# A change to a kernel

A Trainium2 kernel in raw Bass for eight cores. Each change is traced through the code before it is run; then its result is given, and at the end why.

## The inputs

From the reference program:

~~~python
kernel_name = 'mk_seq_postln_d1_jaxref_1024_42eae8'
~~~

The reference program's inputs, by name, type and shape, before any split over the cores:

~~~text
L0_attn_x: float32 [4, 4096, 1024]
L0_attn_W1_q: float32 [2048, 64]
L0_attn_W2_q: float32 [2048, 64]
L0_attn_W1_k: float32 [1024, 64]
L0_attn_W2_k: float32 [1024, 64]
L0_attn_W_v: float32 [1024, 1024]
L0_attn_b_v: float32 [1024]
L0_attn_W_o: float32 [1024, 1024]
L0_attn_b_o: float32 [1024]
L0_ffn_w_router: float32 [1024, 8]
L0_ffn_w_gate: float32 [8, 1024, 1408]
L0_ffn_w_up: float32 [8, 1024, 1408]
L0_ffn_w_down: float32 [8, 1408, 1024]
~~~

## The kernel

This version passes the check below. Parts that the changes do not touch are left out, as marked.

~~~python
from contextlib import ExitStack
import numpy as np
import ml_dtypes
import concourse.bass as bass
import concourse.mybir as mybir
from concourse.bass_utils import run_bass_kernel_spmd
F32 = mybir.dt.float32
I32 = mybir.dt.int32
U16 = mybir.dt.uint16
U32 = mybir.dt.uint32
BF16 = mybir.dt.bfloat16
AF = mybir.ActivationFunctionType
ALU = mybir.AluOpType
AX = mybir.AxisListType
B, T, D, H, DH, C6 = 4, 4096, 1024, 16, 64, 6
NKT = 32
NSLOT = 16
NG = 4
HFF = 1408
NE = 8
NHC = 11
CAP = 576
HALF = CAP // 2
SLOT_TILES = [(0, 128), (128, 128), (256, 128), (384, 128), (512, 64)]
SLOT_ROWS = NE * CAP
GU = NHC * 2 * 8 * 128
WD = NHC * D
BIG = GU + WD + 8 * NSLOT * 128
ROW = D + 8
NOWHERE = 8192.0
SCALE = float(6.0 ** -0.5)
JSIGN = [1.0, -1.0, 1.0, 1.0, -1.0, 1.0]
TILES_A = [0, 3, 4, 7, 8, 11, 12, 15, 16, 19, 20, 23, 24, 27, 28, 31]
TILES_B = [1, 2, 5, 6, 9, 10, 13, 14, 17, 18, 21, 22, 25, 26, 29, 30]
def parts(g, s):
    if s < 8 * g + 2:
        return [(s, 0, 0)]
    if s < 8 * g + 4:
        return [(s, 128, 128), (s + 4, 384, 0)]
    return [(s, 256, 0), (s + 1, 256, 256)]
def nsteps(g):
    return 8 * g + 5
def build_program():
    nc = bass.Bass("TRN2", target_bir_lowering=False)
    xt_h = nc.dram_tensor("x_t", [128, NSLOT, 8, 257], F32, kind="ExternalInput").ap()
    xq_h = nc.dram_tensor("xq", [NSLOT * 128, D], F32, kind="ExternalInput").ap()
    masks_h = nc.dram_tensor("masks", [128, NG, 8, 128], BF16, kind="ExternalInput").ap()
    ident_h = nc.dram_tensor("ident_hbm", [128, 128], F32, kind="ExternalInput").ap()
    wkq_h = nc.dram_tensor("w_kq", [128, 8, 384], F32, kind="ExternalInput").ap()
    wv_h = nc.dram_tensor("W_v", [128, 8, D], F32, kind="ExternalInput").ap()
    bvt_h = nc.dram_tensor("b_v_t", [128, 8, 128], F32, kind="ExternalInput").ap()
    signs_h = nc.dram_tensor("signs", [128, H // 2], F32, kind="ExternalInput").ap()
    wo_h = nc.dram_tensor("W_o", [D, D], F32, kind="ExternalInput").ap()
    bob_h = nc.dram_tensor("b_o_b", [128, D], F32, kind="ExternalInput").ap()
    wr_h = nc.dram_tensor("w_router", [D, NE], F32, kind="ExternalInput").ap()
    wgu_h = nc.dram_tensor("w_gate_up", [NE, 128, NHC, 2, 8, 128], F32, kind="ExternalInput").ap()
    wd_h = nc.dram_tensor("w_down", [NE, 128, NHC, D], F32, kind="ExternalInput").ap()
    tri_h = nc.dram_tensor("tri", [128, 256], BF16, kind="ExternalInput").ap()
    slot0_h = nc.dram_tensor("slot0", [128, NE], F32, kind="ExternalInput").ap()
    xs_h = nc.dram_tensor("x_slots", [SLOT_ROWS, ROW], U16, kind="Internal").ap()
    xr_h = nc.dram_tensor("x_rows", [NSLOT * 128, D], BF16, kind="Internal").ap()
    own_h = nc.dram_tensor("own_slot", [128, 5 * NE], F32, kind="ExternalInput").ap()
    tok_h = nc.dram_tensor("own_token", [128, NSLOT], F32, kind="ExternalInput").ap()
    out_h = nc.dram_tensor("out_q", [NSLOT * 128, D], F32, kind="ExternalOutput").ap()
    with ExitStack() as st0:
        sb = lambda *a: st0.enter_context(nc.sbuf_tensor(*a))
        sem = lambda n: st0.enter_context(nc.semaphore(n))
# ... lines 68 to 85 left out
        with ExitStack() as st1:
            sb1 = lambda *a: st1.enter_context(nc.sbuf_tensor(*a))
            Vb = big[:, 0:NKT * H // 2 * 3 * DH].rearrange("p (k h n) -> p k h n", k=NKT, h=H // 2)
            masks = sb1("masks_sb", [128, NG, 8, 128], BF16)
            wo_sb = sb1("wo_sb", [128, 8, D], BF16)
# ... lines 91 to 93 left out
            JLKT = sb1("JLKT", [128, NKT * 128], BF16)
            LQT = sb1("LQT", [128, NSLOT * 128], BF16)
            with ExitStack() as stA:
                phase_a(nc, stA, sem, xt_h, ident_h, wkq_h, wv_h, wr_h, tri_h, slot0_h, own_h, tok_h, signs_h, masks_h, wo_h, bob_h, bvt_h,
                        xs_h, ident, rtr_f, rtr, epsb, tri, slot0, own_slot, tok, signs, masks, wo_sb, bob, bvt, Vb, JLKT, LQT)
            with ExitStack() as stB:
                phase_b(nc, stB, sem, xq_h, masks, wo_sb, bob, bvt, attnT, signs, ident, xr_h, comb_t,
                        rtr, epsb, tri, slot0, tok, slots, most, xs_h, Vb, JLKT, LQT, moved, wgu_h, wd_h, big, wgu, wd0, gu_in, wd_in)
        fullest = nc.values_load(most[0:1, 0:1])
        with nc.If(fullest <= CAP):
            with ExitStack() as stS:
                routed_experts(nc, stS, sem, wgu_h, wd_h, out_h, xs_h, xr_h, ident, own_slot, epsb, moved, big, wgu, wd0, gu_in, wd_in)
        with nc.Else():
            with ExitStack() as stD:
                dense_experts(nc, stD, sem, wgu_h, wd_h, out_h, xr_h, ident, comb_t, epsb, moved, big, wgu, wd0, gu_in, wd_in)
    return nc
def phase_a(nc, st, sem, xt_h, ident_h, wkq_h, wv_h, wr_h, tri_h, slot0_h, own_h, tok_h, signs_h, masks_h, wo_h, bob_h, bvt_h,
            xs_h, ident, rtr_f, rtr, epsb, tri, slot0, own_slot, tok, signs, masks, wo_sb, bob, bvt, Vb, JLKT, LQT):
    sb = lambda *a: st.enter_context(nc.sbuf_tensor(*a))
    ps = lambda *a: st.enter_context(nc.psum_tensor(*a))
# ... lines 114 to 145 left out
    def v_room(kt):
        return Vb[:, kt].rearrange("p q (i d) -> p q i d", i=3)[:, :, 0:3:2, :]
    with nc.Block() as blk:
        @blk.gpsimd
        def _(g):
            def load_x(j):
                if j >= 3:
                    g.wait_ge(other, j - 2)
                g.dma_start(out=xt[j % 3][:], in_=xt_h[:, j]).then_inc(x_in[j % 3], 16)
            load_x(0)
            for c in range(4):
                part = slice(2 * c, 2 * c + 2)
                g.dma_start(out=wv[:, part, :], in_=wv_h[:, part, :]).then_inc(weights[c], 16)
                g.dma_start(out=wkq[:, part, :], in_=wkq_h[:, part, :]).then_inc(weights[c], 16)
            load_x(1)
            load_x(2)
            g.dma_start(out=ident[:], in_=ident_h).then_inc(ready, 16)
            g.dma_start(out=rtr_f[:], in_=wr_h.rearrange("(dc p) n -> p dc n", p=128)).then_inc(ready, 16)
            g.dma_start(out=tri[:], in_=tri_h).then_inc(ready, 16)
            g.dma_start(out=slot0[:], in_=slot0_h).then_inc(ready, 16)
            g.dma_start(out=signs[:], in_=signs_h).then_inc(ready, 16)
            g.dma_start(out=own_slot[:], in_=own_h).then_inc(ready, 16)
            g.dma_start(out=tok[:], in_=tok_h).then_inc(ready, 16)
            for j in range(3, NSLOT):
                load_x(j)
                if j == 4:
                    g.dma_start(out=masks[:], in_=masks_h).then_inc(late, 16)
                if 5 <= j < 9:
                    part = slice(2 * (j - 5), 2 * (j - 4))
                    g.dma_start(out=wo_sb[:, part, :],
                                in_=wo_h.rearrange("(dc p) n -> p dc n", p=128)[:, part, :]).then_inc(late, 16)
                if j == 9:
                    g.dma_start(out=bob[:], in_=bob_h).then_inc(late, 16)
                if j == 10:
                    g.dma_start(out=bvt, in_=bvt_h).then_inc(late, 16)
            g.wait_ge(ready, 16 * 7)
            g.wait_ge(late, 16 * 7)
        @blk.sync
        def _(sy):
            sy.wait_ge(zeros, 1)
            for n in range(SLOT_ROWS // 128):
                if n % 4 == 0:
                    sy.wait_ge(other, 5 + n // 4)
                sy.dma_start(out=xs_h[n * 128:(n + 1) * 128, :], in_=zrow[:].bitcast(U16)).then_inc(cleared, 16)
            sy.wait_ge(cleared, 16 * (SLOT_ROWS // 128))
        @blk.tensor
        def _(te):
            def project(j):
                x = xt[j % 3]
                k = pKQ[j % 2]
                te.wait_ge(x_in[j % 3], 16 * (j // 3 + 1))
                if j >= 1:
                    te.wait_ge(v_own, j)
                if j >= 2:
                    te.wait_ge(kq_out, j - 1)
                for dc in range(8):
                    if j == 0 and dc % 2 == 0:
                        te.wait_ge(weights[dc // 2], 32)
                    for nb in range(2):
                        te.matmul(pV[0][:, nb * 512:(nb + 1) * 512], x[:, dc, 1:129], wv[:, dc, nb * 512:(nb + 1) * 512],
                                  start=(dc == 0), stop=(dc == 7))
                    te.matmul(k[:, 0:256], x[:, dc, 1:129], wkq[:, dc, 0:256], start=(dc == 0), stop=False)
                for dc in range(8):
                    ins = te.matmul(k[:, 128:256], x[:, dc, 0:128], wkq[:, dc, 256:384], start=False, stop=(dc == 7))
                ins.then_inc(own, 1)
                if j >= 1:
                    te.wait_ge(v_other, j)
                for dc in range(8):
                    te.matmul(k[:, 256:384], x[:, dc, 129:257], wkq[:, dc, 0:128], start=(dc == 0), stop=(dc == 7))
                    for nb in range(2):
                        ins = te.matmul(pV[1][:, nb * 512:(nb + 1) * 512], x[:, dc, 129:257], wv[:, dc, nb * 512:(nb + 1) * 512],
                                        start=(dc == 0), stop=(dc == 7))
                ins.then_inc(other, 1)
            def turn(j):
                te.wait_ge(scaled, j + 1)
                if j:
                    te.wait_ge(heads_done, j)
                for t in range(3):
                    ins = te.transpose(pL[:, t, :], lsc[j % 2][:, 2 * t:2 * t + 2, :].rearrange("p a b -> p (a b)"), ident[:])
                ins.then_inc(turned, 1)
            for j in range(NSLOT):
                project(j)
                if j == 2:
                    te.wait_ge(ready, 16 * 7)
                if j >= 2:
                    turn(j - 2)
            turn(NSLOT - 2)
            turn(NSLOT - 1)
        @blk.vector
        def _(v):
# ... lines 236 to 276 left out
            v.memset(lsc[1][:], 0.0)
            v.memset(Vb[:, :, :, DH:2 * DH], 1.0)
            v.drain()
            for j in range(NSLOT):
# ... lines 281 to 291 left out
        def _(s):
            def take_kq(j):
                s.wait_ge(other, j + 1)
                if j:
                    s.wait_ge(outered, j)
                s.copy(kq[:], pKQ[j % 2][:].rearrange("p (n w i) -> p n w i", w=2, i=4))
                s.drain().then_inc(kq_out, 1)
            def take_own(j):
                s.wait_ge(own, j + 1)
                s.copy(v_room(2 * j), pV[0][:].rearrange("p (q i d) -> p q i d", i=2, d=DH))
                s.drain().then_inc(v_own, 1)
            def norm(j):
                s.wait_ge(squared, j + 1)
                if j >= 2:
                    s.wait_ge(scaled, j - 1)
                s.activation(rln[:], ssq[j % 2][:], AF.Ln)
                s.drain()
                s.activation(rnrm[j % 2][:], rln[:], AF.Exp, bias=0.0, scale=-0.5)
                s.drain().then_inc(normed, 1)
            def take_heads(j):
                s.wait_ge(turned, j + 1)
                s.copy(JLKT[:, 2 * j * 128:(2 * j + 1) * 128], pL[:, 0, :])
                s.copy(JLKT[:, (2 * j + 1) * 128:(2 * j + 2) * 128], pL[:, 2, :])
                s.copy(LQT[:, j * 128:(j + 1) * 128], pL[:, 1, :])
                s.drain().then_inc(heads_done, 1)
            for j in range(NSLOT):
                take_own(j)
                take_kq(j)
                norm(j)
                if j >= 2:
                    take_heads(j - 2)
            take_heads(NSLOT - 2)
            take_heads(NSLOT - 1)
RING = 6
RES = 3
def phase_b(nc, st, sem, xq_h, masks, wo_sb, bob, bvt, attnT, signs, ident, xr_h, comb_t,
            rtr, epsb, tri, slot0, tok, slots, most, xs_h, Vb, JLKT, LQT, moved, wgu_h, wd_h, big, wgu, wd0, gu_in, wd_in):
    sb = lambda *a: st.enter_context(nc.sbuf_tensor(*a))
    ps = lambda *a: st.enter_context(nc.psum_tensor(*a))
    LQZ = sb("LQZ", [128, 2, 512], BF16)
    PT = [sb("PT%d" % i, [128, 2, 512], BF16) for i in range(RING)]
# ... lines 333 to 361 left out
    pS = [ps("pS%d" % i, [128, 2, 512], F32) for i in range(2)]
    pAV = ps("pAV", [128, 2, 512], F32)
    pX = ps("pX", [128, D], F32)
    q_spread = sem("qs")
    score = sem("sc")
    expd = sem("exp")
    masked = sem("msk")
    av = sem("av")
    av_out = sem("avo")
    sums = sem("sms")
    inverted = sem("inv")
# ... lines 373 to 384 left out
    route = sem("rt")
    logits = sem("lgt")
    soft_in = sem("sfi")
    soft = sem("sft")
# ... lines 389 to 391 left out
    kept = sem("kpt")
    def step(g, p, s):
        return sum(8 * nsteps(i) for i in range(g)) + p * nsteps(g) + s
    def place_of(n):
        for g in range(NG):
            if n < step(g + 1, 0, 0):
                r = n - step(g, 0, 0)
                return g, r // nsteps(g), r % nsteps(g)
    def after(P):
        return step(P // 8, P % 8, nsteps(P // 8))
    def behind(n, d):
        for P in range(8 * NG):
            if n == after(P) + d:
                return P
    def diag(g, p, s):
        return 40 * g + 5 * p + s - 8 * g
    def rooms(g):
        if g < NG - 1:
            return [pX[:]] * 4
        return [pX[:]] + [b[:].rearrange("p a b -> p (a b)") for b in (pS[0], pS[1], pAV)]
    def turned(room, half):
        return room[:, half * 512:half * 512 + 512].bitcast(BF16).rearrange("p (a b) -> p a b", a=8)
    STEPS = step(NG, 0, 0)
    LAST = 8 * NG - 1
    def by_scalar(P):
        return P < 16 or P % 8 == 7
    def inversions(P):
        return sum(1 for i in range(P + 1) if by_scalar(i))
    def rest(qt):
        return res_last if qt == NSLOT - 1 else res[qt % RES][:]
    EVERY = [0, 22, 36, 50]
    SOON = dict(add=8, moments=9, deviation=10, subtract=11, split=12, turn_hi=15, turn_lo=16, take_hi=17, take_lo=18,
                router=20, logits=21)
    LATER = dict(add=8, moments=9, deviation=12, subtract=13, split=14, turn_hi=18, turn_lo=19, take_hi=20, take_lo=21,
                 router=23, logits=24)
    WORK = [None, SOON, LATER, LATER]
    def worked(n, name):
        g = place_of(n)[0]
        for qq in range(4):
            if g and n == step(g, 0, 0) + 7 + qq * EVERY[g] + WORK[g][name]:
                return qq
    def routing(n, d):
        g = place_of(n)[0]
        return g and n == step(g, 0, 0) + 7 + 3 * EVERY[g] + WORK[g]["logits"] + d
    with nc.Block() as blk:
        @blk.gpsimd
        def _(gq):
            gq.wait_ge(bias_set, 1)
            for g in range(NG):
                for qt in range(4 * g, 4 * g + 4):
                    if qt < NSLOT - 1:
                        gq.wait_ge(xq_in[qt % RES], 16 * (qt // RES + 1))
                    else:
                        gq.wait_ge(xq_last, 16)
                    gq.tensor_tensor(rest(qt), rest(qt), bob[:], ALU.add)
                    gq.drain().then_inc(resid, 1)
                if g == NG - 1:
                    gq.wait_ge(av_out, 16 * NG)
                    for hc in range(NHC):
                        gq.dma_start(out=wgu[:, hc], in_=wgu_h[0, :, hc]).then_inc(gu_in[hc], 16)
                gq.wait_ge(placed, g + 1)
                for qt in range(4 * g, 4 * g + 4):
                    for j in range(2):
                        gq.indirect_dma_start(
                            out=xs_h, out_offset=bass.IndirectOffsetOnAxis(ap=slots[:, qt, j:j + 1], axis=0),
                            in_=acc_t[:, qt % 4, :].bitcast(U16), in_offset=None,
                            bounds_check=SLOT_ROWS - 1, oob_is_err=False).then_inc(moved, 16)
        @blk.sync
        def _(sy):
            def keep(qt):
                sy.wait_ge(xf, qt + 1)
                sy.dma_start(out=xr_h[qt * 128:(qt + 1) * 128, :], in_=acc_t[:, qt % 4, 0:D]).then_inc(kept, 16)
            for qt in range(NSLOT - 1):
                if qt >= RES:
                    sy.wait_ge(xf, qt - RES + 1)
                sy.dma_start(out=rest(qt), in_=xq_h[qt * 128:(qt + 1) * 128, :]).then_inc(xq_in[qt % RES], 16)
                if qt >= RES:
                    keep(qt - RES)
            sy.wait_ge(av_out, 16 * NG)
            sy.dma_start(out=rest(NSLOT - 1), in_=xq_h[(NSLOT - 1) * 128:NSLOT * 128, :]).then_inc(xq_last, 16)
            for qt in range(NSLOT - 1 - RES, NSLOT):
                keep(qt)
            sy.wait_ge(kept, 16 * NSLOT)
        @blk.tensor
        def _(te):
            def scores(g, p, s):
                n = step(g, p, s)
                if s == 0:
                    te.wait_ge(q_spread, 8 * g + p + 1)
                if n >= 2:
                    te.wait_ge(expd, n - 1)
                for kc, off, at in parts(g, s):
                    for i in range(2):
                        half = slice(64 * i, 64 * i + 64)
                        ins = te.matmul(pS[n % 2][:, i, at:at + 512 - off], JLKT[half, kc * 128:(kc + 1) * 128],
                                        LQZ[half, p % 2, off:512], start=True, stop=True,
                                        tile_position=(64 * i, 0))
                ins.then_inc(score, 1)
            def attend(g, p, s):
                n = step(g, p, s)
                if s >= 8 * g:
                    te.wait_ge(masked, diag(g, p, s) + 1)
                else:
                    te.wait_ge(expd, n + 1)
                for i in range(2):
                    if s == 0 and n:
                        te.wait_ge(av_out, 2 * (8 * g + p) - 1 + i)
                    for kc, off, at in parts(g, s):
                        ins = te.matmul(pAV[:, i, off:512], Vb[:, kc, p, 64 * i:64 * i + 128],
                                        PT[n % RING][:, i, at:at + 512 - off],
                                        start=(kc == 0), stop=(kc == 8 * g + 5))
                ins.then_inc(av, 1)
            def due(n):
                return [m for m in (n - 4, n - 3) if m >= 0 and (place_of(m)[2] == 0) == (m == n - 4)]
            def project(g, qq, c0, c1):
                room = rooms(g)[qq]
                if c0 == 0:
                    te.wait_ge(attn_done, 8 * (g + 1))
                    if g == NG - 1:
                        te.wait_ge(av_out, 16 * NG)
                    if g < NG - 1 and qq == 0 and g:
                        te.wait_ge(placed, g)
                    if g == NG - 1 and qq == 0:
                        te.wait_ge(placed, g)
                    if g < NG - 1 and qq:
                        te.wait_ge(logits, 4 * g + qq)
                for cp in range(c0, c1):
                    for nb in range(2):
                        ins = te.matmul(room[:, nb * 512:(nb + 1) * 512], attnT[g % 2][:, cp, qq * 128:(qq + 1) * 128],
                                        wo_sb[:, cp, nb * 512:(nb + 1) * 512], start=(cp == 0), stop=(cp == 7))
                if c1 == 8:
                    ins.then_inc(wo, 1)
# ... lines 524 to 528 left out
            def turn_lo(g, qq):
                for dc in range(8):
                    ins = te.transpose(turned(rooms(g)[qq], 1)[:, dc, :], xlo_t[:, dc * 128:(dc + 1) * 128], ident[:])
                ins.then_inc(xf_t, 1)
            def router(g, qq):
                te.wait_ge(xf_td, 2 * (4 * g + qq + 1))
                room = rooms(g)[qq]
                for dc in range(8):
                    te.matmul(room[:, 0:16], xfT_t[:, dc, :], rtr[:, dc, :], start=(dc == 0), stop=False)
                for dc in range(8):
                    ins = te.matmul(room[:, 0:8], xfTlo_t[:, dc, :], rtr[:, dc, 0:8], start=False, stop=(dc == 7))
                ins.then_inc(route, 1)
            def count(g):
                te.wait_ge(picked, g + 1)
                for t in range(4):
                    te.matmul(pX[:, 8 * t:8 * t + 8], tri[:, 0:128], chosen[:, t, :], start=True, stop=False)
                    for u in range(t):
                        te.matmul(pX[:, 8 * t:8 * t + 8], tri[:, 128:256], chosen[:, u, :], start=False, stop=False)
                    ins = te.matmul(pX[:, 8 * t:8 * t + 8], tri[:, 128:256], chosen_sum[:], start=False, stop=True)
                ins.then_inc(counted, 1)
            for g in range(NG):
                for p in range(8):
                    for s in range(nsteps(g)):
                        n = step(g, p, s)
                        scores(g, p, s)
                        for m in due(n):
                            attend(*place_of(m))
                        if 3 <= n < 11:
                            dc = n - 3
                            for nb in range(2):
                                ins = te.matmul(pX[:, nb * 512:(nb + 1) * 512], bvt[:, dc, :],
                                                wo_sb[:, dc, nb * 512:(nb + 1) * 512], start=(dc == 0), stop=(dc == 7))
                            if dc == 7:
                                ins.then_inc(bias_in, 1)
                        if g:
                            o = (n - step(g, 0, 0) - 7) % EVERY[g]
                            qq = (n - step(g, 0, 0) - 7) // EVERY[g]
                            if 0 <= qq < 4 and o < 8:
                                if g == 1 and qq == 0 and o == 0:
                                    te.wait_ge(bias_set, 1)
                                project(g - 1, qq, o, o + 1)
                            if worked(n, "turn_hi") is not None:
                                turn_hi(g - 1, worked(n, "turn_hi"))
                            if worked(n, "turn_lo") is not None:
                                turn_lo(g - 1, worked(n, "turn_lo"))
                            if worked(n, "router") is not None:
                                router(g - 1, worked(n, "router"))
                            if routing(n, 5):
                                count(g - 1)
            for m in range(STEPS - 3, STEPS):
                attend(*place_of(m))
            for qq in range(3):
                project(NG - 1, qq, 0, 8)
            for qq in range(4):
                turn_hi(NG - 1, qq)
                turn_lo(NG - 1, qq)
                if qq == 0:
                    project(NG - 1, 3, 0, 8)
                router(NG - 1, qq)
            count(NG - 1)
            te.wait_ge(placed, NG)
            te.matmul(pX[:, 32:40], tri[:, 128:256], chosen_sum[:], start=True, stop=True).then_inc(counted, 1)
        @blk.scalar
        def _(s):
            def exps(n):
                s.wait_ge(score, n + 1)
                if n >= RING:
                    s.wait_ge(av, n - RING + 1)
                s.activation(PT[n % RING][:], pS[n % 2][:], AF.Exp, bias=0.0, scale=SCALE).then_inc(expd, 1)
            def invert(P):
                s.wait_ge(sums, P + 1)
                s.activation(inv[:], inv[:], AF.Ln)
                s.drain()
                s.activation(inv[:], inv[:], AF.Exp, bias=0.0, scale=-1.0)
                s.drain().then_inc(inverted, 1)
            def deviation(qt):
                s.wait_ge(var, qt + 1)
                s.activation(rln1[:], mv[:, 1:2], AF.Ln, bias=epsb[:, 0:1], scale=1.0)
                s.drain()
                s.activation(rstd1[:], rln1[:], AF.Exp, bias=0.0, scale=-0.5)
                s.drain().then_inc(rstd, 1)
            def softmax(g):
                s.wait_ge(soft_in, g + 1)
                s.activation(e8[:], l8[:], AF.Exp)
                s.drain().then_inc(soft, 1)
            for n in range(STEPS):
                g = place_of(n)[0]
                exps(n)
                P = behind(n, 4)
                if P is not None and by_scalar(P):
                    invert(P)
                if worked(n, "deviation") is not None:
                    deviation(4 * (g - 1) + worked(n, "deviation"))
                if routing(n, 2):
                    softmax(g - 1)
            def take_hi(qt):
                s.wait_ge(xf_t, 2 * qt + 1)
                s.wait_ge(route, qt)
                s.copy(xfT_t[:], turned(rooms(NG - 1)[qt % 4], 0))
                s.drain().then_inc(xf_td, 1)
            def take_lo(qt):
                s.wait_ge(xf_t, 2 * qt + 2)
                s.copy(xfTlo_t[:], turned(rooms(NG - 1)[qt % 4], 1))
                s.drain().then_inc(xf_td, 1)
            invert(LAST)
            deviation(NSLOT - 4)
            for qt in range(NSLOT - 4, NSLOT):
                if qt + 1 < NSLOT:
                    deviation(qt + 1)
                take_hi(qt)
                take_lo(qt)
            softmax(NG - 1)
        @blk.vector
        def _(v):
            def mask(g, p, s):
                n = step(g, p, s)
                d = s - 8 * g
                both = PT[n % RING]
                v.wait_ge(expd, n + 1)
                if d < 2:
                    v.tensor_mul(both[:, :, 0:128], both[:, :, 0:128],
                                 masks[:, g, d, :].unsqueeze(1).broadcast_to([128, 2, 128]))
                elif d < 4:
                    v.tensor_mul(both[:, :, 0:256], both[:, :, 0:256],
                                 masks[:, g, 2 * d - 2:2 * d, :].rearrange("p a b -> p (a b)").unsqueeze(1).broadcast_to([128, 2, 256]))
                else:
                    for i in range(2):
                        quarters = both[:, i, :].rearrange("p (k b) -> p k b", k=4)[:, 0:4:2, :]
                        v.tensor_mul(quarters, quarters, masks[:, g, 6:8, :])
                v.drain().then_inc(masked, 1)
            def spread_q(P):
                g, p = P // 8, P % 8
                if P >= 2:
                    q = P - 2
                    v.wait_ge(score, after(q))
                v.tensor_scalar(LQZ[:, p % 2, :], LQT[:, g * 512:(g + 1) * 512], signs[:, p:p + 1], None, ALU.mult)
                v.drain().then_inc(q_spread, 1)
            def take_av(P):
                v.wait_ge(av, after(P))
                for i in range(2):
                    v.tensor_copy(avs[:, i, :], pAV[:, i, :])
                    v.drain().then_inc(av_out, 1)
            def gather_sums(P):
                v.tensor_copy(inv[0:64, :], avs[64:128, 0, :])
                v.tensor_copy(inv[64:128, :], avs[0:64, 1, :])
                v.drain().then_inc(sums, 1)
            def scale_heads(P):
                g, p = P // 8, P % 8
                if by_scalar(P):
                    v.wait_ge(inverted, inversions(P))
                else:
                    v.reciprocal(inv[:], inv[:])
                    v.drain()
                if g >= 2 and p == 0:
                    v.wait_ge(wo, 4 * (g - 1))
                v.tensor_tensor(attnT[g % 2][0:64, p, :], avs[0:64, 0, :], inv[0:64, :], ALU.mult)
                v.tensor_tensor(attnT[g % 2][64:128, p, :], avs[64:128, 1, :], inv[64:128, :], ALU.mult)
                v.drain().then_inc(attn_done, 1)
# ... lines 687 to 699 left out
            def normalize(g, qq):
                subtract(g, qq)
                split(g, qq)
            def subtract(g, qq):
# ... lines 704 to 706 left out
                if qt:
                    v.wait_ge(xf_t, 2 * qt)
                if g and qq == 0:
                    v.wait_ge(moved, 16 * 8 * g)
                    v.wait_ge(kept, 16 * 4 * g)
# ... lines 712 to 731 left out
            def take_logits(g, qq):
                v.wait_ge(route, 4 * g + qq + 1)
                v.tensor_copy(lg[:, qq, :], rooms(g)[qq][:, 0:16])
                v.drain().then_inc(logits, 1)
            def each(ap):
                return ap.unsqueeze(2).broadcast_to([128, 4, NE])
            def softmax_in(g):
                v.tensor_tensor(l8[:], lg[:, :, 0:8], lg[:, :, 8:16], ALU.add)
                v.drain()
                v.reduce_max(one4[:], l8[:], axis=AX.X)
                v.drain()
                v.tensor_tensor(l8[:], l8[:], each(one4[:]), ALU.subtract)
                v.drain().then_inc(soft_in, 1)
            def choose(g):
                v.wait_ge(soft, g + 1)
                v.reduce_sum(one4[:], e8[:], axis=AX.X)
                v.drain()
                v.reciprocal(two4[:], one4[:])
                v.drain()
                v.tensor_tensor(scr[:], e8[:], each(two4[:]), ALU.mult)
                v.drain()
                for t in range(4):
                    v.max(top[:, t, :], scr[:, t, :])
                v.drain()
                v.tensor_tensor(one4[:], top[:, :, 0], top[:, :, 1], ALU.add)
                v.memset(top[:, :, 2:8], -1.0e30)
                v.drain()
                for t in range(4):
                    v.match_replace(swept[:, t, :], top[:, t, :], scr[:, t, :], -2.0e30)
                v.tensor_scalar(one4[:], one4[:], 1.0, 1e-20, ALU.mult, ALU.add)
                v.drain()
                v.tensor_single_scalar(mask8[:], swept[:], -1.0e29, ALU.is_lt)
                v.reciprocal(two4[:], one4[:])
                v.drain()
                v.tensor_copy(chosen[:], mask8[:])
                v.drain().then_inc(picked, 1)
                v.tensor_mul(pick[:], mask8[:], scr[:])
                v.drain()
                v.tensor_tensor(comb_t[:, 4 * g:4 * g + 4, :], pick[:], each(two4[:]), ALU.mult)
                v.drain()
            def place(g):
                cg = comb_t[:, 4 * g:4 * g + 4, :]
                pos = pX[:, 0:32].rearrange("p (t e) -> p t e", t=4)
                v.wait_ge(counted, g + 1)
                v.tensor_tensor(sl[:], pos, slot0[:].unsqueeze(1).broadcast_to([128, 4, NE]), ALU.add)
                v.tensor_scalar(slm[:], pos, float(CAP), 65536.0, ALU.is_ge, ALU.mult)
                v.reduce_sum(group_sum[:], chosen[:].rearrange("p t e -> p e t"), axis=AX.X)
                v.drain()
                v.tensor_add(chosen_sum[:], chosen_sum[:], group_sum[:])
                v.tensor_add(sl[:], sl[:], slm[:])
                v.drain()
                v.tensor_mul(slm[:], sl[:], mask8[:])
                v.scalar_tensor_tensor(sln[:], sl[:], -8192.0, mask8[:], ALU.add, ALU.mult)
                v.drain()
                v.tensor_reduce(one4[:], sln[:], axis=AX.X, op=ALU.min)
                v.reduce_max(two4[:], slm[:], axis=AX.X)
                v.drain()
                v.tensor_scalar(slots[:, 4 * g:4 * g + 4, 0], one4[:], 8192.0, None, ALU.add)
                v.tensor_copy(slots[:, 4 * g:4 * g + 4, 1], two4[:])
                v.tensor_tensor(sln[:], sln[:], each(one4[:]), ALU.is_equal)
                v.tensor_tensor(slm[:], slm[:], each(two4[:]), ALU.is_equal)
                v.tensor_scalar(tags[:, :, 1], one4[:], 8192.0, None, ALU.add)
                v.tensor_copy(tags[:, :, 0], tok[:, 4 * g:4 * g + 4])
                v.drain()
                v.tensor_mul(sln[:], sln[:], cg)
                v.tensor_mul(slm[:], slm[:], cg)
                v.drain()
                v.reduce_sum(tags[:, :, 2], sln[:], axis=AX.X)
                v.reduce_sum(tags[:, :, 3], slm[:], axis=AX.X)
                v.drain().then_inc(placed, 1)
            v.memset(chosen_sum[:], 0.0)
            v.drain()
            spread_q(0)
            for n in range(STEPS):
                g, p, s = place_of(n)
                if behind(n, 6) is not None:
                    scale_heads(behind(n, 6))
                if behind(n, 2) is not None:
                    take_av(behind(n, 2))
                if s >= 8 * g:
                    mask(g, p, s)
                if behind(n, 3) is not None:
                    gather_sums(behind(n, 3))
                if s == 1 and 8 * g + p < LAST:
                    spread_q(8 * g + p + 1)
                if n == 14:
                    v.wait_ge(bias_in, 1)
                    v.tensor_tensor(bob[:], pX[:], bob[:], ALU.add)
                    v.drain().then_inc(bias_set, 1)
                if worked(n, "add") is not None:
                    add_rest(g - 1, worked(n, "add"))
                if worked(n, "moments") is not None:
                    moments(g - 1, worked(n, "moments"))
                if worked(n, "subtract") is not None:
                    subtract(g - 1, worked(n, "subtract"))
                if worked(n, "split") is not None:
                    split(g - 1, worked(n, "split"))
                if worked(n, "take_hi") is not None:
                    take_hi(g - 1, worked(n, "take_hi"))
                if worked(n, "take_lo") is not None:
                    take_lo(g - 1, worked(n, "take_lo"))
                if worked(n, "logits") is not None:
                    take_logits(g - 1, worked(n, "logits"))
                if routing(n, 1):
                    softmax_in(g - 1)
                if routing(n, 3):
                    choose(g - 1)
                if routing(n, 6):
                    place(g - 1)
            take_av(LAST)
            gather_sums(LAST)
            scale_heads(LAST)
            add_rest(NG - 1, 0)
            moments(NG - 1, 0)
            for qq in range(4):
                if qq < 3:
                    add_rest(NG - 1, qq + 1)
# ... lines 849 to 862 left out
def dense_experts(nc, st, sem, wgu_h, wd_h, out_h, xr_h, ident, comb_t, epsb, moved, big, wgu, wd_sb, gu_in, wd0_in):
    sb = lambda *a: st.enter_context(nc.sbuf_tensor(*a))
    ps = lambda *a: st.enter_context(nc.psum_tensor(*a))
# ... lines 866 to 895 left out
    PER = 4 * NHC
    with nc.Block() as blk:
        @blk.gpsimd
        def _(g):
            g.wait_ge(moved, 16 * 2 * NSLOT)
            g.dma_start(out=wd_sb, in_=wd_h[0]).then_inc(wd0_in[0], 16)
            for e in range(1, NE):
                for hc in range(NHC):
                    g.wait_ge(gate, PER * (e - 1) + 4 * (hc + 1))
                    g.dma_start(out=wgu[:, hc, 0],
                                in_=wgu_h[e, :, hc, 0]).then_inc(wg_in, 16)
                    g.wait_ge(up, PER * (e - 1) + 4 * (hc + 1))
                    g.dma_start(out=wgu[:, hc, 1],
                                in_=wgu_h[e, :, hc, 1]).then_inc(wu_in, 16)
                g.wait_ge(down, NSLOT * e)
                g.dma_start(out=wd_sb, in_=wd_h[e]).then_inc(wd_in, 16)
        @blk.tensor
        def _(te):
# ... lines 914 to 921 left out
            for e in range(NE):
                if e:
                    te.wait_ge(wg_in, 16 * NHC * e)
                else:
                    for hc in range(NHC):
                        te.wait_ge(gu_in[hc], 16)
# ... lines 928 to 944 left out
                if e:
                    te.wait_ge(wd_in, 16 * e)
                else:
                    te.wait_ge(wd0_in[0], 16)
                te.wait_ge(hidden, PER * (e + 1))
# ... lines 950 to 958 left out
        def _(s):
            for e in range(NE):
                for i in range(PER):
                    n = PER * e + i
                    s.wait_ge(gate, n + 1)
                    if n >= 2:
                        s.wait_ge(hidden, n - 1)
                    s.activation(sG[n % 2][:], pG[n % 2][:], AF.Silu)
                    s.drain().then_inc(silu, 1)
            for t in range(NSLOT):
                s.wait_ge(var, t + 1)
                s.activation(rln2[:], st2[:, 1:2], AF.Ln, bias=epsb[:, 0:1], scale=1.0 / D)
                s.drain()
                s.activation(rstd2[:], rln2[:], AF.Exp, bias=0.0, scale=-0.5)
                s.drain().then_inc(rstd, 1)
        @blk.vector
        def _(v):
            for t in range(NSLOT):
                v.wait_ge(xf_t, t + 1)
                v.tensor_copy(xfT[:, :, t * 128:(t + 1) * 128], pT3[:])
                v.drain().then_inc(xfT_done, 1)
            for e in range(NE):
                for i in range(PER):
                    n = PER * e + i
                    hc, tc = i // 4, i % 4
                    v.wait_ge(silu, n + 1)
                    v.wait_ge(up, n + 1)
                    v.tensor_tensor(ht_sb[:, hc, tc * 512:(tc + 1) * 512], sG[n % 2][:], pU[n % 2][:], ALU.mult)
                    v.drain().then_inc(hidden, 1)
                for t in range(NSLOT):
                    v.wait_ge(down, NSLOT * e + t + 1)
                    if e < NE - 1:
                        v.scalar_tensor_tensor(acc_t[:, t, :], pD[:], comb_t[:, t, e:e + 1], acc_t[:, t, :],
                                               ALU.mult, ALU.add)
                        v.drain().then_inc(added, 1)
                        continue
                    v.scalar_tensor_tensor(acc_t[:, t, :], pD[:], comb_t[:, t, e:e + 1], acc_t[:, t, :],
                                           ALU.mult, ALU.add, accum_out=st2[:, 0:1])
                    v.drain().then_inc(added, 1)
                    v.tensor_scalar(st2[:, 0:1], st2[:, 0:1], 1.0 / D, None, ALU.mult)
                    v.drain()
                    v.tensor_scalar(xc2, acc_t[:, t, :], st2[:, 0:1], None, ALU.subtract)
                    v.drain()
                    v.scalar_tensor_tensor(sq2, xc2, 1.0, xc2, ALU.mult, ALU.mult, accum_out=st2[:, 1:2])
                    v.drain().then_inc(var, 1)
                    v.wait_ge(rstd, t + 1)
                    if t:
                        v.wait_ge(out_st, 16 * t)
                    v.tensor_scalar(outst[t % 2], xc2, rstd2[:, 0:1], None, ALU.mult)
                    v.drain().then_inc(out_set, 1)
        @blk.sync
        def _(sy):
            sy.wait_ge(moved, 16 * 2 * NSLOT)
            sy.dma_start(out=acc_t[:], in_=xr_h.rearrange("(t p) d -> p t d", p=128)).then_inc(acc_in, 16)
            for t in range(NSLOT):
                sy.wait_ge(out_set, t + 1)
                sy.dma_start(out=out_h[t * 128:(t + 1) * 128, :], in_=outst[t % 2]).then_inc(out_st, 16)
            sy.wait_ge(out_st, 16 * NSLOT)
ZB = 5
def routed_experts(nc, st, sem, wgu_h, wd_h, out_h, xs_h, xr_h, ident, own_slot, epsb, moved, big, wgu, wd0, gu_in, wd_in):
    sb = lambda *a: st.enter_context(nc.sbuf_tensor(*a))
    ps = lambda *a: st.enter_context(nc.psum_tensor(*a))
# ... lines 1021 to 1062 left out
    PER = 2 * NHC
    def room(e, t):
        return (10 * e + 10 + t if e < NE - 1 else 10 * e + 5 + t) % 2
    def loads(e):
        return e // 3 + (e % 3 > 0)
    def rows_stores(i, n):
        return (n - i + ZB - 1) // ZB
    def out_stores(i, n):
        return (n - i + 1) // 2 - (5 - i + 1) // 2
    with nc.Block() as blk:
        @blk.gpsimd
        def _(g):
            def load_gate_up(e, hc):
                g.dma_start(out=wgu[:, hc], in_=wgu_h[e, :, hc]).then_inc(gu_in[hc], 16)
            def load_down(e):
                g.dma_start(out=wd[e % 2], in_=wd_h[e]).then_inc(wd_in[e % 2], 16)
            def fetch_sums(e):
                g.wait_ge(indexed, e + 1)
                g.wait_ge(turned, 5 * (e + 1))
                for i in range(ZB):
                    g.wait_ge(rows_st[i], 16 * rows_stores(i, 5 * e))
                for t, (r0, nr) in enumerate(SLOT_TILES):
                    g.indirect_dma_start(
                        out=xs[e % 3][0:nr, t, 0:D], out_offset=None, in_=xr_h,
# ... lines 1087 to 1106 left out
            for e in range(NE):
                for hc in range(NHC):
                    if e + 1 < NE:
                        g.wait_ge(up, PER * e + 2 * (hc + 1))
                        load_gate_up(e + 1, hc)
                    if e and hc == 1:
                        fetch_sums(e)
                for t in range(5):
# ... lines 1115 to 1124 left out
        def _(sy):
            def load_slots(e):
                if e >= 3:
                    sy.wait_ge(summed, 5 * (e - 2))
                    sy.wait_ge(indexed, e - 2)
                sy.dma_start(out=xs[e % 3][:, 0:4, :].bitcast(U16),
                             in_=xs_h[e * CAP:e * CAP + 512, :].rearrange("(t p) d -> p t d", p=128)).then_inc(xs_in[e % 3], 16)
                sy.dma_start(out=xs[e % 3][0:64, 4, :].bitcast(U16), in_=xs_h[e * CAP + 512:(e + 1) * CAP, :]).then_inc(xs_in[e % 3], 16)
            sy.wait_ge(moved, 16 * 2 * NSLOT)
            for t, (r0, nr) in enumerate(SLOT_TILES):
                sy.dma_start(out=xs[0][0:nr, t, :].bitcast(U16), in_=xs_h[r0:r0 + nr, :]).then_inc(xs_first[t], 16)
            for t in range(5):
                sy.wait_ge(xs_first[t], 16)
            for e in range(1, NE):
                load_slots(e)
            for e in range(NE - 3, NE):
                sy.wait_ge(xs_in[e % 3], 32 * loads(e))
        @blk.tensor
        def _(te):
            def turn(e, t):
                r0, nr = SLOT_TILES[t]
                u = t if e == 0 else 10 * e - 5 + t
                if e:
                    te.wait_ge(xs_in[e % 3], 32 * loads(e))
                else:
                    te.wait_ge(xs_first[t], 16)
                if t >= 2:
# ... lines 1152 to 1161 left out
            for e in range(NE):
                te.wait_ge(xsT_done, 5 * (e + 1) if e else 3)
                for hc in range(NHC):
                    te.wait_ge(gu_in[hc], 16 * (e + 1))
                    for hf in range(2):
                        if e == 0 and hc == 0 and hf == 1:
                            te.wait_ge(xsT_done, 5)
                        n = PER * e + 2 * hc + hf
# ... lines 1170 to 1181 left out
                        ins.then_inc(up, 1)
                    if hc >= 2 and hc % 2 == 0 and e + 1 < NE:
                        turn(e + 1, hc // 2 - 1)
                te.wait_ge(wd_in[e % 2], 16 * (e // 2 + 1))
                te.wait_ge(hidden, PER * (e + 1))
                for t, (r0, nr) in enumerate(SLOT_TILES):
                    k = 5 * e + t
                    if t >= 2:
                        te.wait_ge(summed, k - 1)
                    elif e < NE - 1:
                        te.wait_ge(xsT_done, 5 * (e + 2))
                    else:
                        te.wait_ge(summed, 5 * e)
                    for hc in range(NHC):
                        for nb in range(2):
                            if t < 4:
                                ins = te.matmul(pD[room(e, t)][:, nb * 512:(nb + 1) * 512], ht[:, hc, r0:r0 + nr],
                                                wd[e % 2][:, hc, nb * 512:(nb + 1) * 512], start=(hc == 0), stop=(hc == NHC - 1))
                            else:
                                ins = te.matmul(pD[room(e, t)][64 * nb:64 * nb + 64, nb * 512:(nb + 1) * 512], ht[:, hc, r0:r0 + nr],
                                                wd[e % 2][:, hc, nb * 512:(nb + 1) * 512], start=(hc == 0), stop=(hc == NHC - 1),
# ... lines 1203 to 1205 left out
        def _(s):
            def take_turned(e, t):
                r0, nr = SLOT_TILES[t]
                u = t if e == 0 else 10 * e - 5 + t
                s.wait_ge(turned, 5 * e + t + 1)
                s.copy(xsT[e % 2][:, :, r0:r0 + nr], pDT[u % 2][:, :, 0:nr])
                s.drain().then_inc(xsT_done, 1)
            def finish(e, t):
                k, nr = 5 * e + t, SLOT_TILES[t][1]
                b = k % 2
                s.wait_ge(summed, k + 1)
                if e:
                    s.activation(zsq[0:nr, :], z[b][0:nr, :], AF.Square, bias=zst[0:nr, b, 0:1], scale=1.0,
                                 accum_out=zst[0:nr, b, 1:2])
                    s.drain()
                    s.activation(zln[0:nr, :], zst[0:nr, b, 1:2], AF.Ln, bias=epsb[0:nr, 0:1], scale=1.0 / D)
                    s.drain()
                    s.activation(zrstd[0:nr, b:b + 1], zln[0:nr, :], AF.Exp, bias=0.0, scale=-0.5)
                    s.drain().then_inc(rstd, 1)
                if e < NE - 1:
                    if k >= ZB:
                        s.wait_ge(rows_st[k % ZB], 16 * (k // ZB))
                    s.copy(zb[k % ZB][0:nr, :], z[b][0:nr, :])
                    s.drain().then_inc(rounded, 1)
            for t in range(5):
                take_turned(0, t)
            for e in range(NE):
                for hc in range(NHC):
                    for hf in range(2):
                        n = PER * e + 2 * hc + hf
                        s.wait_ge(gate, n + 1)
                        if n >= 2:
                            s.wait_ge(hidden, n - 1)
                        s.activation(sg[n % 2][:], pG[n % 2][:, 0:HALF], AF.Silu)
                        s.drain().then_inc(silu, 1)
                    if hc >= 2 and hc % 2 == 0 and e + 1 < NE:
                        take_turned(e + 1, hc // 2 - 1)
                    if e and hc == 0:
                        finish(e - 1, 4)
                for t in range(4):
                    finish(e, t)
            finish(NE - 1, 4)
# ... lines 1248 to 1359 left out
        for half in (0, 64):
# ... lines 1361 to 1368 left out
    before = np.arange(128)[:, None] < np.arange(128)[None, :]
# ... lines 1370 to 1379 left out
        tiles = TILES_A if v_ == 0 else TILES_B
# ... lines 1381 to 1398 left out
        tiles = TILES_A if v_ == 0 else TILES_B
# ... lines 1400 to 1404 left out
~~~

## The check

Each version is built for the chip and then run in the instruction-level simulator with its race detector on. The run must end, and the outputs must be finite and agree with the reference within bounds. A version can fail by a data race, a semaphore race, a deadlock, NaN or inf, wrong values, a read of memory that it has not written, or a refusal by the build. The simulator fills memory that was never written with NaN and refuses most reads of bytes that still belong to an earlier tile.

## Change 1, to the kernel above

~~~diff
--- before.py
+++ after.py
@@ -493,13 +493,17 @@
                     te.wait_ge(masked, diag(g, p, s) + 1)
                 else:
                     te.wait_ge(expd, n + 1)
-                for i in range(2):
-                    if s == 0 and n:
-                        te.wait_ge(av_out, 2 * (8 * g + p) - 1 + i)
-                    for kc, off, at in parts(g, s):
-                        ins = te.matmul(pAV[:, i, off:512], Vb[:, kc, p, 64 * i:64 * i + 128],
-                                        PT[n % RING][:, i, at:at + 512 - off],
-                                        start=(kc == 0), stop=(kc == 8 * g + 5))
+                for kc, off, at in parts(g, s):
+                    for c in range(2):
+                        for h in range(2):
+                            i = (c + h) % 2
+                            half = slice(64 * h, 64 * h + 64)
+                            if kc == 0 and c == 0 and n:
+                                te.wait_ge(av_out, 2 * (8 * g + p) - 1 + i)
+                            ins = te.matmul(pAV[:, i, off:512], Vb[half, kc, p, 64 * i:64 * i + 128],
+                                            PT[n % RING][half, i, at:at + 512 - off],
+                                            start=(kc == 0 and c == 0), stop=(kc == 8 * g + 5 and c == 1),
+                                            tile_position=(64 * h, 0))
                 ins.then_inc(av, 1)
             def due(n):
                 return [m for m in (n - 4, n - 3) if m >= 0 and (place_of(m)[2] == 0) == (m == n - 4)]
~~~

### Trace

1. The diff has one hunk, in `attend` on TensorE. The loop over heads `i` with one K=128 matmul per key chunk becomes a loop `kc`, `c`, `h` with `i = (c + h) % 2`. Each matmul now contracts over 64 partitions (`Vb[half, ...]`, `PT[n % RING][half, ...]`) with `tile_position=(64 * h, 0)`. It touches the two banks of `pAV` (`[128, 2, 512]` F32, one 2 KiB bank per `i`), the wait on `av_out`, the `start`/`stop` flags and the carrier of `ins.then_inc(av, 1)`.

2. Order of issue for one chunk `kc`:
 - m1: c=0, h=0, i=0: rows 0-63, bank `pAV[:, 0]`.
 - m2: c=0, h=1, i=1: rows 64-127, bank `pAV[:, 1]`.
 - m3: c=1, h=0, i=1: rows 0-63, bank `pAV[:, 1]`.
 - m4: c=1, h=1, i=0: rows 64-127, bank `pAV[:, 0]`.
 Every matmul has M=128 (`64 * i:64 * i + 128` columns of `Vb`), so each writes all four quadrants of its bank, columns `off:512`.

3. Is the arithmetic complete? Head 0 gets keys 0-63 from m1 and keys 64-127 from m4. Head 1 gets keys 64-127 from m2 and keys 0-63 from m3. The partition axis of both `Vb` and `PT` is the key within the chunk, so the two halves sum to the old contraction. Each (i, h) pair occurs exactly once per chunk, and the sums match the old ones if the writes land in order.

4. Are the operands legal? For h=1 both `Vb[half, ...]` and `PT[...][half, ...]` start at partition 64, which matches row position 64. The output starts at partition 0, matching column position 0. The Trainium skill, "TensorE: Matmul & The Clock Gate", requires the tile position to equal these start partitions, and it does here. N is `512 - off` ≤ 512 fp32, inside one bank. No new tensor is allocated, so there is no space to add up.

5. Flags. `kc == 0` arises only at s=0: for g=0, `parts(0, 0)` gives `[(0, 0, 0)]`, s=2 gives chunks 2 and 6, s=4 gives 4 and 5. With `start=(kc == 0 and c == 0)`, m1 starts bank 0 and m2 starts bank 1, each with off=0 and the full 512 columns. m3 and m4 carry no start and accumulate. Each bank gets exactly one start per head pair. `stop` fires at `kc == 8 * g + 5` with c=1: for g=0 that is the second part of s=4, m3 for bank 1 and m4 for bank 0; for g=3, s=28 gives chunks 28 and 29, and 29 = 8·3+5. One stop per bank, on its last write. No clearing of another group's bits occurs.

6. The wait on `av_out`. `take_av(P)` copies i=0 then i=1, each followed by `v.drain().then_inc(av_out, 1)`, so `av_out` reaches 2P+1 and then 2P+2. For P = 8g+p = 1, m1 (i=0) waits for 2·1−1+0 = 1, the copy of bank 0 for P=0; m2 (i=1) waits for 2, the copy of bank 1. For P=16 the values are 31 and 32; for P=31, 61 and 62. `kc == 0` coincides with `s == 0`, and `n` is zero only for P=0. m3 and m4 come after both waits in the stream. The write-after-read against VectorE stays closed by this line, with values equal to the old ones.

7. Could the wait deadlock? `take_av(P-1)` needs `av >= after(P-1)`, produced by the attend calls of the earlier pair, which precede in the TensorE stream. The set of waits and the one increment per step are unchanged, so the cycle structure is as before and no new cycle forms.

8. The increment of `av`. It rides on m4 of the last part. The Trainium skill, "TensorE: Matmul & The Clock Gate", states that matmuls start and end in program order, so an increment on the last one covers the earlier ones. `exps(n)` with `s.wait_ge(av, n - RING + 1)` and `take_av` with `v.wait_ge(av, after(P))` therefore still see finished reads of `PT` and finished writes of `pAV`. The reads of `PT` sit behind the untouched `masked`/`expd` waits, and the bytes read are the same as before, split in two.

9. Neighbours on TensorE within the banks. m1 and m2 use different row tiles and different banks, which is the arrangement `scores` uses with `pS[n % 2][:, i, ...]`. The question is the next pair. m2 writes `pAV[:, 1, off:512]` from row tile 64. m3, the very next instruction, writes the same columns of the same bank from row tile 0. Between them stands no `wait_ge`, no drain and no increment: the only wait in the loop is guarded by `c == 0`, and it concerns VectorE's copies.

10. Does program order protect m2 and m3? Ordered starts and ends do not exclude overlap: matmuls on different row groups run concurrently, a few nanoseconds apart. The Trainium skill, "PSUM — Partial Sum Buffer", states that different row tiles may not access one bank at the same time, that software must synchronise them, and that two such writes into one bank and quadrant raise the collision error from four fp32 columns upward. Here the width is 512 columns at s=0. m2 is the starting write and m3 accumulates on it, in all four quadrants. Nothing in the printed lines orders the end of m2 before the start of m3.

11. The same holds for bank 0. m1 (row tile 0) and m4 (row tile 64) have no semaphore between them. Across chunks, m4 of one chunk (row 64, bank 0) is directly followed by m1 of the next (row 0, bank 0), as with chunks 2 and 6 at g=0, s=2, whose columns 128:512 and 384:512 overlap. The swap `(c + h) % 2` separates the banks only within one value of `c`, never across the boundary from c=0 to c=1.

12. First occurrence. `due(n)` returns step 0 at n=4, since a step with s=0 is taken at `n - 4`; step 1 also falls due at n=4 through `n - 3`. So `attend(0, 0, 0)` is the first call, and its m2/m3 pair on `pAV[:, 1, 0:512]` is the first unordered pair. It repeats on every step through the last three calls after the loop.

13. Left out are `turn_hi`, `add_rest`, `moments` and others, some of which use `pAV` through `rooms(NG - 1)`; `project` still waits for `av_out >= 16 * NG`, whose count is unchanged.

14. Weighing. Values, flags, operand placement and semaphore counts all close. The one fault is the pair of writes from different row tiles into one `pAV` bank with no synchronisation, present in every call of `attend` and independent of the other engines' schedule. Wrong sums would only follow from it later. The forecast is a PSUM bank conflict, reported as a data race at the first `attend` call, between m2 and m3 on `pAV[:, 1]`.

Verdict before the run: it fails with a data race (chance of passing: 14 in 100).

### Result

The version failed with a data race.

~~~text
PsumBankConflict: PSUM bank conflict (core 0): PE WRITE(pAV) and the earlier PE WRITE(pAV) both use PSUM bank 5, partitions 0-31, and nothing orders them: the earlier instruction is PE instruction #964 and engine PE is only synchronized with PE instructions through #952. PSUM collision: two Tensor Engine matmuls from different row tiles (stationary operands at SBUF partitions 64 and 0, tiling mode 64x128) write the same PSUM bank quadrant (partitions 0-127 and 0-127) without ordering. The PE array runs different row tiles of one tiling mode concurrently; on trn2 this is NRT error 1004 (PSUM_COLLISION) at 4 or more fp32 columns per matmul and silently wrong sums at 1-2 columns.
Prior Instruction I-2129 :  PE Matmult out=[dt.float32@pAV_set+512:[[1024, 128], [1, 512]]] in=[dt.bfloat16@PT0_set+66048:[[1024, 64], [1, 512]], dt.bfloat16@big_set+3211328:[[50176, 64], [1, 128]]] start_tensor_calc=True stop_tensor_calc=False tile_size=(64, 128) tile_position=(64, 0) 
Current Instruction I-2130 :  PE Matmult out=[dt.float32@pAV_set+512:[[1024, 128], [1, 512]]] in=[dt.bfloat16@PT0_set+512:[[1024, 64], [1, 512]], dt.bfloat16@big_set+64:[[50176, 64], [1, 128]]] start_tensor_calc=False stop_tensor_calc=False tile_size=(64, 128) tile_position=(0, 0) 
~~~

## Trying a fix

Steps 9 to 12 found this fault. I-2129 is m2 (row tile 64, `start` True) and I-2130 is m3 (row tile 0), both 512 columns of `pAV[:, 1]` in PSUM bank 5; PE is synchronized with itself only through #952, before #964. Completion waits are needed at each swap and between steps.

~~~diff
--- before.py
+++ after.py
@@ -368,4 +368,5 @@
     masked = sem("msk")
     av = sem("av")
+    crossed = sem("avcross")
     av_out = sem("avo")
     sums = sem("sms")
@@ -494,6 +495,11 @@
                 else:
                     te.wait_ge(expd, n + 1)
-                for kc, off, at in parts(g, s):
-                    for c in range(2):
+                if n:
+                    te.wait_ge(av, n)
+                for c in range(2):
+                    if c:
+                        ins.then_inc(crossed, 1)
+                        te.wait_ge(crossed, n + 1)
+                    for kc, off, at in parts(g, s):
                         for h in range(2):
                             i = (c + h) % 2
~~~

Within one `c`, each bank keeps one row tile across all parts. `crossed` reaches n + 1 when the last c=0 matmul of step n ends, and `av` reaches n when step n - 1 ends, since `attend` runs in step order. TensorE meets both waits itself, so no cycle forms. Each bank still has one start and one stop per pair. The risks are one more semaphore, counting to 544, and a fault hidden by the first; both look small. Chance of passing: 88 in 100.

The patched version passed the check.

The run bears out the cause, and the patch cures it: c=1 waits on `crossed`, and each later step waits on `av`. It was not run on a chip. No run tested either wait alone. At s=0 with n above zero "needed [...] between steps" is too strong: `av_out` at 2P−1 already implies `av >= n`. The overlap across both swaps is given up; alternating the order of `c` by step could spare the wait between steps.

## Why change 1 failed

The rule comes from the Trainium skill, "PSUM — Partial Sum Buffer": different row tiles may not write one bank at once, software must order them, and from 4 fp32 columns the chip raises error 1004. The message agrees, so a chip would be harmed too (not run there). In the passing kernel these matmuls spanned all 128 partitions, with no separate row tiles.

The trace in hindsight. The forecast was right. Steps 9 and 10 decided it, and step 12 placed it at `attend(0, 0, 0)`.

One slip, in step 11: m1 and m4 "have no semaphore between them". At `kc == 0` with `n` above zero, the wait on `av_out` before m2 (value 2 for P=1) stands between them. It counts VectorE's copies of the previous pair, so m1 and m4 remain unordered. The step's "directly followed" holds only between chunks of one step: between steps other instructions stand, and where the pair changes the wait on `av_out` orders m4 before the next m1.

Step 13's remark that some left-out functions use `pAV` was a guess at unprinted lines; the verdict did not rest on it. The failing run shows that the build accepted the operands of step 4. The sums of step 3 went unchecked there; the patched version, which keeps the same products in another order, passed the check.

To carry over. When a matmul is split into row tiles with `tile_position`, list the PSUM bank and the quadrants that each matmul writes in issue order, across loop boundaries too. Wherever a quadrant of a bank passes from one row tile to another of the same tiling mode, look for a wait that implies the earlier matmul's completion, directly or through another engine's count, or for an explicit drain, since program order does not keep them from overlapping.
